# A change to a kernel

A Trainium2 kernel in Tile. Each change is traced through the code before it is run; then its result is given, and at the end why.

## The inputs

From the reference program:

~~~python
kernel_name = 'mk_sandwich_d1_jaxref_r8_fc04b2'
~~~

The reference program's inputs, by name, type and shape:

~~~text
L0_attn_hidden_states: float32 [4, 512, 256]
L0_attn_in_proj_w: float32 [1024, 256]
L0_attn_conv_w: float32 [512, 4]
L0_attn_conv_b: float32 [512]
L0_attn_x_proj_w: float32 [48, 512]
L0_attn_dt_proj_w: float32 [512, 16]
L0_attn_dt_proj_b: float32 [512]
L0_attn_A: float32 [512, 16]
L0_attn_D: float32 [512]
L0_attn_out_proj_w: float32 [256, 512]
L0_ffn_w_router: float32 [256, 16]
L0_ffn_we1: float32 [16, 256, 128]
L0_ffn_we3: float32 [16, 256, 128]
L0_ffn_we2: float32 [16, 128, 256]
L0_ffn_ws1: float32 [256, 512]
L0_ffn_ws3: float32 [256, 512]
L0_ffn_ws2: float32 [512, 256]
~~~

## The kernel

This version passes the check below. Parts that the changes do not touch are left out, as marked.

~~~python
from contextlib import ExitStack
import concourse.bass as bass
import concourse.tile as tile
from concourse import mybir
from concourse.bass import ts
from concourse.masks import make_identity
from concourse._compat import with_exitstack
F32 = mybir.dt.float32
AF = mybir.ActivationFunctionType
ALU = mybir.AluOpType
AX = mybir.AxisListType
P = 128
B, L, D = 4, 512, 256
DI = 512
NS = 16
R = 16
KC = 4
E, H, HS = 16, 128, 512
TOPK = 4
EPS = 1e-5
CD = D // P
CI = DI // P
U = 256
NU = U // P
UB = L // U
N = B * UB
SS = 4
CS = P // SS
SG = NS // SS
CG = P // CS
NJ = 2
CP = CG // NJ
CSL = SG * CP
SLOTS = CI * CSL
YS = 2 * CP
FR = 42
START = 16
CH = HS // H
EX = CH + E
EB = 2
NB = EX // EB
MS = R + 1 + 2 * NS
RINGS = dict(
    x=3, xr=2, xn=1, xn_t=3, xp=3, sig=2, xt=4, gate=2, ssm=2, dt=1, u=2, mv=6, rstd=6,
    tail=4, bt=2, ct=2, xg=2, rep=3, delta=3, h=3, dbx=3, hc=11, yg=2, o=1, xn2=1, xn_t2=2, lg=2,
    cw=2, cw_t=1, w13=3, w2=4, cwb=4, th=2, g=3, q=2, res=1, f=1, y=1, h1=1, h3=1, po=1,
)
SHIFTS = dict(
# ... lines 49 to 71 left out
PATIENCE = dict(
# ... lines 73 to 95 left out
GROUPS = dict(
    fA=(1, "x stats rstd norm transpose evict"),
    fB=(1, "pad0 in tail conv sigmoid silu xg0"),
    fC=(1, "x_proj ssm store_bc dt softplus inputs rep"),
    fD=(1, "gin gsig gate xg1"),
    exps=(SLOTS, "exps"),
# ... lines 102 to 120 left out
GROUP_OF = {kind: (g, per) for g, (per, kinds) in GROUPS.items() for kind in kinds.split()}
def shift_of(name):
    kind = name[0] + str(name[2]) if name[0] == "xg" else name[0]
    g, per = GROUP_OF[kind]
    n = name[1] // per
    return SHIFTS[g][n] if g in SHIFTS else 0.0, PATIENCE[g][n] if g in PATIENCE else 0.1
class Plan:
    ACROSS = {
# ... lines 129 to 134 left out
    OTHER = dict(PE=0.15, DVE=0.15, ACT=0.15, POOL=0.15, SP=0.1)
    LAND, RATE = 2.5, 250.0
    TILED, SWITCH = ("sum", "conv", "x_proj", "dt"), 0.1
    BUSY = dict(POOL=5.35, ACT=0.35, SP=6.0)
    def __init__(self, bufs):
        self.bufs, self.tasks, self.names, self.users = bufs, [], {}, {}
    def add(self, name, eng, dur, rank, fn, deps=(), alloc=(), uses=(), kb=0, done=None):
        shift, patience = shift_of(name)
        rank += shift
# ... lines 144 to 153 left out
    def order(self):
        free, landed, was_tiled = dict(self.BUSY), 0.0, False
        filled = {ring: [] for ring in self.bufs}
        waits = {}
        after = {}
# ... lines 159 to 164 left out
        def seen(d, t):
            across = self.ACROSS[d["eng"]]
            return d["done"] if d["done"] is not None else d["end"] + across.get(t["eng"], self.OTHER[d["eng"]])
        def start(t):
            at = free.get(t["eng"], 0.0)
            for d in t["deps"]:
                at = max(at, seen(d, t))
            for ring, _ in t["alloc"]:
                if len(filled[ring]) >= self.bufs[ring]:
                    for d in self.users[filled[ring][-self.bufs[ring]]]:
                        if "end" not in d:
                            return None
                        if d["eng"] != t["eng"]:
                            at = max(at, seen(d, t))
            return at
        while ready:
            first = [t for t in ready if t["done"] is not None]
            if first:
                t = first[0]
                at = 0.0
            else:
                can = [(at, t) for t in ready for at in (start(t),) if at is not None]
                soonest, t = min(can, key=lambda c: (c[0], c[1]["rank"]))
                at, t = min(
                    (c for c in can if c[1]["eng"] == t["eng"] and c[0] <= soonest + c[1]["patience"]),
                    key=lambda c: (c[1]["rank"], c[1]["at"]),
                )
            ready.remove(t)
            for ring, key in t["alloc"]:
                filled[ring].append(key)
            t["start"] = at
            t["end"] = at + t["dur"]
            if t["eng"] == "PE":
                tiled = t["name"][0] in self.TILED
                t["end"] += self.SWITCH * (tiled != was_tiled)
                was_tiled = tiled
            if t["done"] is not None:
                t["end"] = t["done"]
            else:
                free[t["eng"]] = t["end"]
            if t["kb"] and t["done"] is None:
                landed = max(landed, t["end"]) + t["kb"] / self.RATE
                t["end"] = landed + self.LAND
            if t["done"] is None:
                out.append(t)
            for d in after.get(t["at"], ()):
                waits[d["at"]] -= 1
                if not waits[d["at"]]:
                    ready.append(d)
        left = [t["name"] for t in self.tasks if "end" not in t]
        assert not left, left[:20]
        return out
@with_exitstack
def mamba_then_moe(ctx: ExitStack, tc: tile.TileContext, a: dict, out: bass.AP):
    nc = tc.nc
    V, S, G, T = nc.vector, nc.scalar, nc.gpsimd, nc.tensor
    PSUM = bass.MemoryType.PSUM
    ctx.enter_context(tc.manual_schedule())
    const = ctx.enter_context(tc.tile_pool(name="const", bufs=1))
    stat = ctx.enter_context(tc.tile_pool(name="stat", bufs=6))
    work = ctx.enter_context(tc.tile_pool(name="work", bufs=1))
    dram = ctx.enter_context(tc.tile_pool(name="dram", bufs=N, space=bass.MemoryType.DRAM))
    ps_e = ctx.enter_context(tc.tile_pool(name="ps_e", bufs=RINGS["h"], space=PSUM))
    ps = ctx.enter_context(tc.tile_pool(name="ps", bufs=1, space=PSUM))
    x_in = a["x"].rearrange("b (h i p) d -> p (b h) i d", p=P, i=NU)
    out_v = out.rearrange("b (h i p) d -> p (b h) i d", p=P, i=NU)
    xs, xr = {}, {}
    def load_x(n, what=xs, nm="x"):
        what[n] = work.tile([P, NU, D], F32, name=nm, bufs=RINGS[nm])
        nc.sync.dma_start(out=what[n], in_=x_in[:, n])
    xs[0] = work.tile([P, NU, D], F32, name="x", bufs=3)
    nc.sync.dma_start(out=xs[0][:, 0], in_=x_in[:, 0, 0])
    nc.scalar.dma_start(out=xs[0][:, 1], in_=x_in[:, 0, 1])
    w_in = const.tile([P, CD, 2 * DI], F32, name="w_in")
    w_in_v = a["w_in"].rearrange("(k p) e -> p k e", p=P)
    nc.scalar.dma_start(out=w_in[:, :, 0:DI], in_=w_in_v[:, :, 0:DI])
    chan = const.tile([P, CI, KC + 2], F32, name="chan")
    nc.sync.dma_start(out=chan, in_=a["chan"].rearrange("(c p) k -> p c k", p=P))
    w_x = const.tile([P, CI, P // 2], F32, name="w_x")
    nc.sync.dma_start(out=w_x, in_=a["w_x"].rearrange("(c p) k -> p c k", p=P))
    one_row = const.tile([P, 1], F32, name="one_row")
    nc.sync.dma_start(out=one_row, in_=a["one_row"])
    w_dt = const.tile([P, DI], F32, name="w_dt")
    for h in range(2):
        nc.sync.dma_start(out=w_dt[h * P // 2 : h * P // 2 + R + 1, :], in_=a["w_dt"])
    a_rep = const.tile([P, CI, SG, CG], F32, name="a_rep")
    nc.sync.dma_start(out=a_rep, in_=a["a_rep"])
    nc.scalar.dma_start(out=w_in[:, :, DI:], in_=w_in_v[:, :, DI:])
    rsel = work.tile([P, CG, P], F32, name="w2", bufs=4)
    nc.sync.dma_start(out=rsel, in_=a["rsel"])
    for n in range(1, 3):
        load_x(n)
    w_out = const.tile([P, CI, D], F32, name="w_out")
    nc.sync.dma_start(out=w_out, in_=a["w_out"].rearrange("(c p) d -> p c d", p=P))
    w_r = const.tile([P, CD, E], F32, name="w_r")
    nc.sync.dma_start(out=w_r, in_=a["w_router"].rearrange("(k p) e -> p k e", p=P))
    ident = const.tile([P, P], F32, name="ident")
    make_identity(nc, ident)
    mhalf = const.tile([P, NU], F32, name="mhalf")
    G.memset(mhalf, -0.5)
    zero = const.tile([P, 1], F32, name="zero")
    G.memset(zero, 0.0)
    spare = const.tile([P, 1], F32, name="spare")
    S.activation(spare, zero, AF.Exp)
    def warm(n, bank):
        t = ps.tile([P, P], F32, name=bank)
        for _ in range(n):
            T.matmul(t, ident, ident, start=True, stop=True)
    warm(20, "f")
    sel = const.tile([P, CS], F32, name="sel")
    V.tensor_reduce(sel, ident.rearrange("p (m s) -> p m s", s=SS), AX.X, ALU.add)
    hb = const.tile([P, CI], F32, name="hb")
    V.tensor_scalar(hb, chan[:, :, KC], 0.5, None, ALU.mult)
    ident2 = const.tile([P, P // 2], F32, name="ident2")
    V.tensor_tensor(ident2, ident[:, : P // 2], ident[:, P // 2 :], ALU.add)
    taps = const.tile([P, CI, KC, P // 2], F32, name="taps")
    def make_taps():
        for c in range(CI):
            for k in range(KC):
                V.tensor_scalar_mul(taps[:, c, k, :], ident2, chan[:, c, k : k + 1])
    carry = const.tile([P, CI, SG, CG], F32, name="carry")
    conv_b = [chan[:, c, KC : KC + 1] for c in range(CI)]
    d_skip = [chan[:, c, KC + 1 : KC + 2] for c in range(CI)]
    def stats_of(t):
        st = stat.tile([P, 2, 3], F32, name="st", bufs=RINGS["mv"])
        V.bn_stats(st.rearrange("p i k -> p (i k)"), t.rearrange("p i d -> p d i"))
        return st
    def rstd_of(st, eps=EPS):
        rstd = stat.tile([P, NU], F32, name="rstd")
        off = stat.tile([P, NU], F32, name="off")
        G.tensor_scalar(rstd, st[:, :, 2], 1.0 / D, eps, ALU.mult, ALU.add)
        G.tensor_scalar(off, st[:, :, 1], -1.0, None, ALU.mult)
        G.tensor_tensor(rstd, rstd, mhalf, ALU.pow)
        G.tensor_tensor(off, off, rstd, ALU.mult)
        return off, rstd
    def normalize(dst, srcs, mr):
        for i, s in enumerate(srcs):
            S.activation(
                dst[:, i, :], s, AF.Identity, bias=mr[0][:, i : i + 1], scale=mr[1][:, i : i + 1]
            )
    def tiles_of(t):
        return [t[:, i, :] for i in range(NU)]
    plan = Plan(RINGS)
    add = plan.add
    live, q = {}, {}
    tails = {}
    for n in range(N):
        live[n] = {}
    reps, xgs, ygs, deltas, expo, dbxs, hcs, ys = {}, {}, {}, {}, {}, {}, {}, {}
    def ring(pool, shape, nm):
        return pool.tile(shape, F32, name=nm, bufs=RINGS[nm])
    def new_dram(n):
        u = live[n]
        u["xg"] = dram.tile([CI, P, 2, U], F32, name="xg")
        u["bc"] = dram.tile([2, SS, SG, U], F32, name="bc")
        u["rep"] = dram.tile([CI, P, 2, U], F32, name="rep")
    def to_xg(n, w, m, t):
        nc.sync.dma_start(out=live[n]["xg"][ts(m, 2), :, w].rearrange("j p t -> p j t"), in_=t)
    def to_rep(n, m, w, t):
        nc.sync.dma_start(out=live[n]["rep"][ts(m, 2), :, w].rearrange("j p t -> p j t"), in_=t)
    def in_proj(n, m, bank):
        t = q["in", n, m] = ps.tile([P, 2, U], F32, name=bank)
        for j in range(2):
            for k in range(CD):
                T.matmul(
                    t[:, j, :], w_in[:, k, ts(2 * m + j, P)], q["xn_t", n][:, k, :],
                    start=k == 0, stop=k == CD - 1,
                )
    def conv(n, m, banks):
        t = q["conv", n, m] = [ps.tile([P, U], F32, name=b) for b in banks]
        q["sig", n, m] = ring(work, [P, 2, U], "sig")
        q["xt", n, m] = ring(work, [P, 2, U], "xt")
        half = [slice(r * P // 2, (r + 1) * P // 2) for r in range(2)]
        for k in range(KC):
            for j in range(2):
                for r in range(2):
                    T.matmul(
                        t[j][half[r ^ j], :], taps[half[r], 2 * m + j, k, :],
                        q["pad", n, m][half[r], j, k : k + U], start=k == 0, stop=k == KC - 1,
                    )
    def sigmoid(n, m):
        t = q["sig", n, m]
        for j in range(2):
            S.activation(
                t[:, j, :], q["conv", n, m][j], AF.Tanh,
                scale=0.5, bias=hb[:, 2 * m + j : 2 * m + j + 1],
            )
        S.activation(t, t, AF.Copy, scale=0.5, bias=0.5)
    def silu(n, m):
        t = q["xt", n, m]
        for j in range(2):
            V.scalar_tensor_tensor(
                t[:, j, :], q["conv", n, m][j], conv_b[2 * m + j], q["sig", n, m][:, j, :],
                ALU.add, ALU.mult,
            )
    def x_proj(n, bank, between=lambda c: None):
        t = q["x", n] = ps.tile([P, U // 2], F32, name=bank)
        q["ssm", n] = ring(work, [P, U // 2], "ssm")
        for c in range(CI):
            for h in range(2):
                T.matmul(
                    t[ts(h, P // 2), :], w_x[:, c, :], q["xt", n, c // 2][:, c % 2, ts(h, U // 2)],
                    start=c == 0, stop=c == CI - 1,
                )
            if c % 2:
                between(c)
    def ssm(n):
        S.activation(q["ssm", n], q["x", n], AF.Identity, bias=one_row)
    def store_bc(n):
        dst = live[n]["bc"].rearrange("w s g t -> (w s g) t")
        for h in range(2):
            src = q["ssm", n][h * P // 2 + R + 1 : h * P // 2 + MS, :]
            nc.sync.dma_start(out=dst[:, ts(h, U // 2)], in_=src)
    def dt_proj(n, banks):
        t = q["dt", n] = [ps.tile([P, CI, U // 2], F32, name=b) for b in banks]
        q["sp", n] = ring(work, [P, CI, U], "dt")
        for c in range(CI):
            for h in range(2):
                rows = slice(h * P // 2, h * P // 2 + R + 1)
                T.matmul(
                    t[h][:, c, :], w_dt[rows, ts(c, P)], q["ssm", n][rows, :], start=True, stop=True
                )
    def softplus(n):
        for h in range(2):
            S.activation(q["sp", n][:, :, ts(h, U // 2)], q["dt", n][h], AF.Softplus)
    def load_bc(n):
        for w, nm in enumerate(("bt", "ct")):
            t = live[n][nm] = ring(work, [P, SG, U], nm)
            src = live[n]["bc"][w].rearrange("s g t -> s (g t)").partition_broadcast(CS)
            nc.sync.dma_start(out=t.rearrange("p g t -> p (g t)"), in_=src)
    def load_rep(i):
        t = reps[i] = ring(work, [P, CG, 2, U], "rep")
        for g in range(CG):
            src = live[i // CI]["rep"][i % CI, ts(g, CS)].rearrange("p w t -> p (w t)")
            nc.sync.dma_start(
                out=t[:, g].rearrange("p w t -> p (w t)"),
                in_=src.unsqueeze(1).to_broadcast([CS, SS, 2 * U]),
            )
    def place(k):
        return k // SLOTS, k // CSL % CI, k // CP % SG, k % CP
    def exps(k):
        n, c, g, p = place(k)
        h = expo[k] = ps_e.tile([P, NJ, U], F32, name="h")
        dt = reps[n * CI + c]
        for j in range(NJ):
            m = NJ * p + j
            S.activation(h[:, j, :], dt[:, m, 0, :], AF.Exp, scale=a_rep[:, c, g, m : m + 1])
        for j in range(1, NJ):
            S.copy(h[:, j, 0:1], zero)
    def inputs_of(k, parts=1):
        n, c, g, _ = place(k)
        t = dbxs[k // CP] = ring(work, [P, CG, U], "dbx")
        bt = live[n]["bt"][:, g, :].unsqueeze(1).to_broadcast([P, CG, U])
        for i in range(parts):
            m = ts(i, CG // parts)
            G.tensor_tensor(t[:, m], reps[n * CI + c][:, m, 1, :], bt[:, m], ALU.mult)
        if n % UB:
            G.tensor_tensor(t[:, :, 0], t[:, :, 0], deltas[n * CI + c][:, g, :], ALU.add)
    def first():
        st = stats_of(xs[0])
        rstd = stat.tile([P, NU], F32, name="rstd")
        G.tensor_scalar(rstd, st[:, :, 2], 1.0 / D, EPS, ALU.mult, ALU.add)
        G.tensor_tensor(rstd, rstd, mhalf, ALU.pow)
        xn = ring(work, [P, NU, D], "xn")
        for i in range(NU):
            V.tensor_scalar(
                xn[:, i, :], xs[0][:, i, :], st[:, i, 1:2], rstd[:, i : i + 1],
                ALU.subtract, ALU.mult,
            )
        xn_t = q["xn_t", 0] = ring(work, [P, CD, U], "xn_t")
        for k, nm in enumerate(("f", "h1")):
            t = ps.tile([P, U], F32, name=nm)
            for i in range(NU):
                T.transpose(t[:, ts(i, P)], xn[:, i, ts(k, P)], ident)
            (V.tensor_copy if k else S.copy)(xn_t[:, k, :], t)
        make_taps()
        for m in range(2):
            in_proj(0, m, ("h3", "y")[m])
        for m in range(2):
            xp = q["pad", 0, m] = ring(work, [P, 2, KC - 1 + U], "xp")
            G.memset(xp[:, :, 0 : KC - 1], 0.0)
            copy = V.tensor_copy if m else S.copy
            copy(xp[:, :, KC - 1 :], q["in", 0, m])
            t = tails[1, m] = ring(stat, [P, 2, KC - 1], "tail")
            copy(t, q["in", 0, m][:, :, U - KC + 1 :])
        for m in range(2):
            conv(0, m, (("po", "f"), ("h1", "h3"))[m])
        for m in range(2):
            sigmoid(0, m)
        for m in range(2):
            silu(0, m)
        S.activation(spare, zero, AF.Softplus)
        x_proj(0, "y", lambda c: warm(5 - c, "f"))
        ssm(0)
        store_bc(0)
        rp = reps[0] = ring(work, [P, CG, 2, U], "rep")
        us = [ring(work, [P, 2, U], "u") for m in range(2)]
        dt_proj(0, ("po", "h1"))
        warm(4, "f")
        softplus(0)
        dt = [q["sp", 0][:, ts(m, 2), :] for m in range(2)]
        load_bc(0)
        G.tensor_tensor(us[0][:, 0, :], dt[0][:, 0, :], q["xt", 0, 0][:, 0, :], ALU.mult)
        banks = iter("f h3 y po".split())
        spread = {}
        for h in range(2):
            for w, src in enumerate((dt[0][:, 0, :], us[0][:, 0, :])):
                t = spread[h, w] = ps.tile([P, 2, U], F32, name=next(banks))
                for j in range(2):
                    T.matmul(t[:, j, :], rsel[:, 2 * h + j, :], src, start=True, stop=True)
        for h in range(2):
            for w in range(2):
                V.tensor_copy(rp[:, ts(h, 2), w, :], spread[h, w])
        for i in range(2):
            exps(i)
        inputs_of(0, 2)
        G.tensor_tensor(us[0][:, 1, :], dt[0][:, 1, :], q["xt", 0, 0][:, 1, :], ALU.mult)
        for w, t in enumerate((dt, us)):
            nc.sync.dma_start(out=live[0]["rep"][1, :, w], in_=t[0][:, 1, :])
        load_rep(1)
        inputs_of(CP)
        G.tensor_tensor(us[1], dt[1], q["xt", 0, 1], ALU.mult)
        live[0]["dt and u"] = dt[1], us[1]
    for n in range(N):
        new_dram(n)
    first()
    def did(name, alloc=(), uses=(), eng="SP", end=0.0):
        add(name, eng, 0.0, -1.0, None, (), alloc, uses, done=end)
    did(("x", 0), [("x", ("x", 0))])
    for n in range(1, 3):
        did(("x", n), [("x", ("x", n))])
    did(("evict", 0), [("xn_t", ("xn_t", 0))], eng="ACT")
    for m in range(2):
        did(("tail", 0, m), [("tail", ("tail", 1, m))], eng="ACT")
        did(("silu", 0, m), [("xt", ("xt", 0, m))], eng="DVE")
        did(("inputs", 0, m), [("u", ("u", 0, m))], eng="POOL", end=5.35)
    did(("softplus", 0), [("dt", ("sp", 0))], eng="ACT")
    for w in range(2):
        did(("rep", 0, 0, w), (), [("sp", 0), ("u", 0, 0)], end=6.0)
        add(("rep", 0, 1, w), "SP", 0.6, 3.0 + w, lambda w=w: to_rep(0, 1, w, live[0]["dt and u"][w]),
            [("inputs", 0, 1)] if w else [], (), [("u", 0, 1) if w else ("sp", 0)], 256)
    for m in range(2):
        add(("xg", 0, 0, m), "SP", 0.9, 4.0 + m, lambda m=m: to_xg(0, 0, m, q["xt", 0, m]),
            (), (), [("xt", 0, m)], 256)
    did(("bc", 0), [("bt", ("bt", 0)), ("ct", ("ct", 0))])
    for i in range(2):
        did(("reps", i), [("rep", ("rep", i))])
    for i in range(2):
        did(("exps", i), [("h", ("h", i))], [("rep", 0)], eng="ACT")
        did(("dbx", i), [("dbx", ("dbx", i))], [("rep", 0), ("bt", 0)], eng="POOL")
    HOME = {2: ("h1", "h3")}
    def front(n, at, over):
        banks = HOME.get(n, ("f", "h3"))
        bank = banks[0]
        count = [0]
        def rank():
            count[0] += 1
            return at + over * count[0] / 48
        def key(nm, *m):
            return (nm, n) + m
        def once(name, eng, dur, fn, deps=(), alloc=(), uses=(), kb=0):
            prev = (name[0], n - 1) + name[2:]
            deps = list(deps) + ([prev] if prev in plan.names else [])
            add(name, eng, dur, rank(), fn, deps, alloc, uses, kb)
        mine = {}
        def bank_of(m):
            return banks[m] if 0 < n < 4 else bank
        def banked(name, dur, fn, deps, uses, readers):
            once(name, "PE", dur, fn, deps, [(bank_of(name[2]), ("bank", name))], uses)
        if n:
            if n > 2:
                once(key("x"), "SP", 0.5, lambda: load_x(n), (), [("x", key("x"))], (), 256)
            def stats():
                mine["mv"] = stats_of(xs[n])
            def rstd():
                mine["mr"] = rstd_of(mine["mv"])
            def norm():
                mine["xn"] = ring(work, [P, NU, D], "xn")
                normalize(mine["xn"], tiles_of(xs[n]), mine["mr"])
            def transpose():
                t = mine["t"] = ps.tile([P, CD, U], F32, name=bank)
                q["xn_t", n] = ring(work, [P, CD, U], "xn_t")
                for k in range(CD):
                    for i in range(NU):
                        T.transpose(t[:, k, ts(i, P)], mine["xn"][:, i, ts(k, P)], ident)
            def evict():
                S.copy(q["xn_t", n], mine["t"])
# ... lines 552 to 561 left out
            def pad0(m):
                xp = q["pad", n, m] = ring(work, [P, 2, KC - 1 + U], "xp")
                if n % UB:
                    G.tensor_copy(xp[:, :, 0 : KC - 1], tails.pop((n, m)))
                else:
                    G.memset(xp[:, :, 0 : KC - 1], 0.0)
            def pad(m):
                S.copy(q["pad", n, m][:, :, KC - 1 :], q["in", n, m])
                if (n + 1) % UB:
                    t = tails[n + 1, m] = ring(stat, [P, 2, KC - 1], "tail")
                    S.copy(t, q["in", n, m][:, :, U - KC + 1 :])
# ... lines 573 to 584 left out
            for m in range(2):
                once(key("conv", m), "PE", 1.89, lambda m=m: conv(n, m, banks), [("tail", n, m)],
                     [(b, ("bank", key("conv", m), b)) for b in banks] + [("sig", key("sig", m)), ("xt", key("xt", m))],
                     [key("xp", m)])
                held = [("bank", key("conv", m), b) for b in banks]
                once(key("sigmoid", m), "ACT", 1.4, lambda m=m: sigmoid(n, m), [key("conv", m)],
                     (), held + [key("sig", m)])
                once(key("silu", m), "DVE", 0.78, lambda m=m: silu(n, m), [key("sigmoid", m)],
                     (), held + [key("sig", m), key("xt", m)])
                once(key("xg", 0, m), "SP", 0.6, lambda m=m: to_xg(n, 0, m, q["xt", n, m]),
                     [key("silu", m)], (), [key("xt", m)], 256)
            def inputs(m):
                t = mine["u", m] = ring(work, [P, 2, U], "u")
                G.tensor_tensor(t, q["sp", n][:, ts(m, 2), :], q["xt", n, m], ALU.mult)
            once(key("x_proj"), "PE", 1.02, lambda: x_proj(n, bank), [key("silu", 1), key("silu", 0)],
                 [(bank, ("bank", key("x_proj"))), ("ssm", key("ssm"))], [key("xt", 0), key("xt", 1)])
            once(key("ssm"), "ACT", 0.27, lambda: ssm(n), [key("x_proj")], (),
                 [("bank", key("x_proj")), key("ssm")])
            once(key("store_bc"), "SP", 0.4, lambda: store_bc(n), [key("ssm")], (), [key("ssm")], 32)
            held = [("bank", key("dt"), b) for b in banks]
            once(key("dt"), "PE", 1.09, lambda: dt_proj(n, banks), [key("ssm")],
                 [(b, ("bank", key("dt"), b)) for b in banks] + [("dt", key("sp"))], [key("ssm")])
            once(key("softplus"), "ACT", 3.55, lambda: softplus(n), [key("dt")], (), held + [key("sp")])
            for m in range(2):
                once(key("inputs", m), "POOL", 1.23, lambda m=m: inputs(m), [key("softplus")],
                     [("u", key("u", m))], [key("sp"), key("xt", m)])
                once(key("rep", m, 0), "SP", 0.6, lambda m=m: to_rep(n, m, 0, q["sp", n][:, ts(m, 2), :]),
                     [key("softplus")], (), [key("sp")], 256)
                once(key("rep", m, 1), "SP", 0.6, lambda m=m: to_rep(n, m, 1, mine["u", m]),
                     [key("inputs", m)], (), [key("u", m)], 256)
        def gate_in(m):
            in_proj(n, 2 + m, bank_of(m))
            mine["gsig", m] = ring(work, [P, 2, U], "sig")
            mine["gate", m] = ring(work, [P, 2, U], "gate")
        def gate_sigmoid(m):
            t = mine["gsig", m]
            S.activation(t, q["in", n, 2 + m], AF.Tanh, scale=0.5)
        def gate(m):
            V.scalar_tensor_tensor(
                mine["gate", m], mine["gsig", m], 1.0, q["in", n, 2 + m], ALU.add, ALU.mult
            )
        for m in range(2):
            once(key("gin", m), "PE", 1.73, lambda m=m: gate_in(m), [key("evict")],
                 [(bank_of(m), ("bank", key("gin", m))), ("sig", key("gsig", m)), ("gate", key("gate", m))],
                 [key("xn_t")])
            once(key("gsig", m), "ACT", 0.49, lambda m=m: gate_sigmoid(m), [key("gin", m)],
# ... lines 631 to 640 left out
    def decay0(i):
        t = deltas[i] = ring(stat, [P, SG, CG], "delta")
        dt0 = reps[i][:, :, 0, 0].unsqueeze(1).to_broadcast([P, SG, CG])
        G.tensor_tensor(t, a_rep[:, i % CI], dt0, ALU.mult)
    def decay1(i):
        S.activation(deltas[i], deltas[i], AF.Exp)
    def delta(i):
        G.tensor_tensor(deltas[i], deltas[i], carry[:, i % CI], ALU.mult)
    def scan(k):
        n, c, g, p = place(k)
        h, dbx = expo[k], dbxs[k // CP]
        flat = h.rearrange("p j t -> p (j t)")
        V.tensor_tensor_scan(
            flat, flat, dbx[:, ts(p, NJ), :].rearrange("p j t -> p (j t)"), 0.0, ALU.mult, ALU.add
        )
    def times_c(k):
        n, c, g, p = place(k)
        hc = hcs[k] = ring(work, [P, NJ, U], "hc")
        ct = live[n]["ct"][:, g, :].unsqueeze(1).to_broadcast([P, NJ, U])
        V.tensor_tensor(hc, expo[k], ct, ALU.mult)
    def keep(k):
        n, c, g, p = place(k)
        S.copy(carry[:, c, g, ts(p, NJ)], expo[k][:, :, U - 1])
    def sum_y(k0):
        for k in range(k0, k0 + YS):
            n, c, g, p = place(k)
            if k % CSL == 0:
                ys[n, c] = ps.tile([P, U], F32, name="y")
            for j in range(NJ):
                m = NJ * p + j
                T.matmul(
                    ys[n, c][m * CS : (m + 1) * CS, :], sel, hcs[k][:, j, :],
                    start=g == 0, stop=g == SG - 1,
                )
    def load_xg(i):
        xgs[i] = ring(work, [P, 2, U], "xg")
        nc.sync.dma_start(out=xgs[i], in_=live[i // CI]["xg"][i % CI])
    def close(n, c):
        xg = xgs[n * CI + c]
        V.scalar_tensor_tensor(xg[:, 0, :], xg[:, 0, :], d_skip[c], ys[n, c], ALU.mult, ALU.add)
    def gated_y(n, c):
        xg = xgs[n * CI + c]
        if c % 2 == 0:
            ygs[n, c // 2] = ring(work, [P, 2, U], "yg")
        G.tensor_tensor(ygs[n, c // 2][:, c % 2, :], xg[:, 0, :], xg[:, 1, :], ALU.mult)
    for k in range(N * SLOTS):
        n, c, g, p = place(k)
        i = n * CI + c
        if k % SLOTS == 0 and n:
            add(("bc", n), "SP", 1.2, k - 14, lambda n=n: load_bc(n), [("store_bc", n), ("bc", n - 1)],
                [("bt", ("bt", n)), ("ct", ("ct", n))], (), 1024)
        if k % CSL == 0:
            if i > 1:
# ... lines 694 to 710 left out
        if k % CP == 0 and d > 1:
            add(("dbx", d), "POOL", 2.58 if n % UB else 2.32, k - 3, lambda k=k: inputs_of(k),
                [("reps", i), ("bc", n), ("dbx", d - 1)] + ([("delta", i)] if n % UB else []),
                [("dbx", ("dbx", d))], [("rep", i), ("bt", n)] + ([("delta", i)] if n % UB else []))
        add(("scan", k), "DVE", 1.13, k, lambda k=k: scan(k), [("exps", k), ("dbx", d)], (),
            [("h", k), ("dbx", d)])
# ... lines 717 to 735 left out
    def chain(n):
        z = {}
        bank = "f" if n else "h1"
# ... lines 739 to 741 left out
        def step(nm, eng, dur, fn, deps=(), alloc=(), uses=(), kb=0):
            count[0] += 1
            prev = [(nm, n - 1)] if n else []
            add((nm, n), eng, dur, base + 0.05 * count[0], fn, list(deps) + prev, alloc, uses, kb)
        def own(nm):
            return (nm, n)
        def out_proj(h):
            if h == 0:
                z["o"] = ps.tile([P, NU, D], F32, name=bank)
            for i in range(NU):
                for c in range(2 * h, 2 * h + 2):
                    T.matmul(
                        z["o"][:, i, :], ygs[n, h][:, c % 2, ts(i, P)], w_out[:, c, :],
                        start=c == 0 and i == 0, stop=c == CI - 1, skip_group_check=True,
                    )
        def stats1():
            z["mv"] = stats_of(z["o"])
        def rstd1(eps):
            z["mr"] = rstd_of(z["mv"], eps)
        def norm1():
            z["on"] = ring(work, [P, NU, D], "o")
            normalize(z["on"], tiles_of(z["o"]), z["mr"])
        def add1():
            G.tensor_tensor(xr[n], xr[n], z["on"], ALU.add)
        def stats2():
            z["mv"] = stats_of(xr[n])
        def norm2():
            z["xn"] = ring(work, [P, NU, D], "xn2")
            normalize(z["xn"], tiles_of(xr[n]), z["mr"])
        def transpose():
            t = z["t"] = ps.tile([P, CD, U], F32, name=bank)
            r["xn_t"] = ring(work, [P, CD, U], "xn_t2")
            for k in range(CD):
                for i in range(NU):
                    T.transpose(t[:, k, ts(i, P)], z["xn"][:, i, ts(k, P)], ident)
        def evict():
            S.copy(r["xn_t"], z["t"])
        def router():
            t = z["r"] = ps.tile([P, NU, E], F32, name=bank)
            for i in range(NU):
                for k in range(CD):
                    T.matmul(
                        t[:, i, :], r["xn_t"][:, k, ts(i, P)], w_r[:, k, :],
                        start=k == 0, stop=k == CD - 1,
                    )
        def row(t):
            return t.unsqueeze(2).to_broadcast([P, NU, E])
        def pads():
            z["lg"] = ring(stat, [P, NU, E + TOPK], "lg")
            G.memset(z["lg"][:, :, E:], -1.0)
        def logits():
            z["red"] = stat.tile([P, NU], F32, name="red", bufs=2)
            V.tensor_reduce(z["red"], z["r"], AX.X, ALU.max, negate=True)
        def exp():
            for i in range(NU):
                S.activation(z["lg"][:, i, 0:E], z["r"][:, i, :], AF.Exp, bias=z["red"][:, i : i + 1])
        def choose():
            lg = z["lg"]
            top = stat.tile([P, NU, 8], F32, name="top", bufs=2)
            z["rest"] = stat.tile([P, NU, E + TOPK], F32, name="rest", bufs=2)
            for i in range(NU):
                V.max(top[:, i, :], lg[:, i, 0:E])
            V.memset(top[:, :, TOPK:], -1.0)
            for i in range(NU):
                V.match_replace(z["rest"][:, i, :], top[:, i, :], lg[:, i, :], 0.0)
        def chosen():
            z["cw"] = ring(stat, [P, NU, E], "cw")
            G.tensor_tensor(z["cw"], z["lg"][:, :, 0:E], z["rest"][:, :, 0:E], ALU.subtract)
        def total():
            z["sum"] = stat.tile([P, NU], F32, name="sum", bufs=2)
            V.tensor_reduce(z["sum"], z["cw"], AX.X, ALU.add)
            V.reciprocal(z["sum"], z["sum"])
        def share():
            G.tensor_tensor(z["cw"], z["cw"], row(z["sum"]), ALU.mult)
        def turn():
            t = z["w"] = ps.tile([P, U], F32, name=bank)
            for i in range(NU):
                T.transpose(t[0:E, ts(i, P)], z["cw"][:, i, :], ident)
        def weigh():
            z["cw_t"] = ring(work, [E, U], "cw_t")
            S.mul(z["cw_t"], z["w"][0:E, :], 0.5 * TOPK / (TOPK + 1))
        def store_cw():
            r["cw"] = dram.tile([E, U], F32, name="cwd")
            nc.sync.dma_start(out=r["cw"], in_=z["cw_t"])
        add(("xr", n), "SP", 0.5, base - 6, lambda: load_x(n, xr, "xr"),
            [("xr", n - 1)] if n else [], [("xr", own("xr"))], (), 256)
# ... lines 828 to 853 left out
    def load_w(i):
        weights[i] = ring(work, [P, EB, 2 * D], "w13")
        nc.sync.dma_start(out=weights[i], in_=a["w13"][i % NB])
    def load_w2(i):
        weights2[i] = ring(work, [P, EB, D], "w2")
        nc.sync.dma_start(out=weights2[i], in_=a["w2"][i % NB])
    def load_cw(i):
        n, m = divmod(i, NB)
        t = cws[i] = ring(work, [P, EB, U], "cwb")
        src = routed[n]["cw"][ts(m - CH // EB, EB), :].partition_broadcast(P)
        nc.sync.dma_start(out=t, in_=src)
    def hidden(i, w, nm):
        t = hid[i, w] = ps.tile([P, EB, U], F32, name=nm)
        x = routed[i // NB]["xn_t"]
        for j in range(EB):
            for k in range(CD):
                T.matmul(
                    t[:, j, :], weights[i][:, j, ts(CD * w + k, P)], x[:, k, :],
                    start=k == 0, stop=k == CD - 1,
                )
    def act(i):
        th = hid[i, "th"] = ring(work, [P, EB, U], "th")
        S.activation(th, hid[i, 0], AF.Tanh, scale=0.5)
        t = gs[i] = ring(work, [P, EB, U], "g")
        if i % NB < CH // EB:
            S.mul(t, hid[i, 0], 0.5 / (TOPK + 1))
        else:
            S.copy(t, hid[i, 0])
    def weighted(i):
        G.tensor_tensor(gs[i], gs[i], cws[i], ALU.mult)
    def gated(i):
        t = hid[i, "q"] = ring(work, [P, EB, U], "q")
        V.scalar_tensor_tensor(t, hid[i, "th"], 1.0, hid[i, 1], ALU.add, ALU.mult)
    def product(i):
        G.tensor_tensor(gs[i], gs[i], hid[i, "q"], ALU.mult)
    def down(i):
        n, m = divmod(i, NB)
        if m == 0:
            acc[n] = ps.tile([P, NU, D], F32, name="po")
        for j in range(EB):
            for t in range(NU):
                T.matmul(
                    acc[n][:, t, :], gs[i][:, j, ts(t, P)], weights2[i][:, j, :],
                    start=m == 0 and j == 0 and t == 0, stop=m == NB - 1 and j == EB - 1,
                    skip_group_check=True,
                )
    def experts(n):
        z = {}
        r = routed[n]
        for m in range(NB):
# ... lines 904 to 914 left out
            add(("act", i), "ACT", 0.96, at - 4, lambda i=i: act(i), [("h1", i)],
                [("th", ("th", i)), ("g", ("g", i))], [("h1b", i)])
            add(("h3", i), "PE", 1.73, at + 2 * third, lambda i=i: hidden(i, 1, "h3"),
                [("h1", i)] + before("h3"), [("h3", ("h3b", i))], [("xn_t2", n), ("w13", i)])
            add(("gated", i), "DVE", 0.595, at - 4, lambda i=i: gated(i), [("h3", i), ("act", i)],
                [("q", ("q", i))], [("th", i), ("h3b", i)])
            ready = [("gated", i)]
            if m >= CH // EB:
# ... lines 923 to 932 left out
        def finish():
            z["o"] = ring(work, [P, NU, D], "res")
            S.copy(z["o"], acc[n])
        def stats():
            z["mv"] = stats_of(z["o"])
        def rstd():
            z["mr"] = rstd_of(z["mv"])
        def norm():
            normalize(z["o"], tiles_of(z["o"]), z["mr"])
        def plus():
            G.tensor_tensor(z["o"], z["o"], xr[n], ALU.add)
        def store():
            nc.sync.dma_start(out=out_v[:, n], in_=z["o"])
        def last_rstd():
            st = z["mv"]
            z["rstd"] = stat.tile([P, NU], F32, name="rstd")
            G.tensor_scalar(z["rstd"], st[:, :, 2], 1.0 / D, EPS, ALU.mult, ALU.add)
            G.tensor_tensor(z["rstd"], z["rstd"], mhalf, ALU.pow)
        def last_norm():
            z["o"] = ring(work, [P, NU, D], "res")
            for i in range(NU):
                V.tensor_scalar(
                    z["o"][:, i, :], acc[n][:, i, :], z["mv"][:, i, 1:2], z["rstd"][:, i : i + 1],
                    ALU.subtract, ALU.mult,
                )
        def last_plus(i):
            G.tensor_tensor(z["o"][:, i, :], z["o"][:, i, :], xr[n][:, i, :], ALU.add)
        def last_store(i):
            (S if i else nc.sync).dma_start(out=out_v[:, n, i, :], in_=z["o"][:, i, :])
        at = SLOTS * (n + 2) + START
        if n == N - 1:
            z["o"] = None
            add(("fstats", n), "DVE", 0.6, at, lambda: z.update(mv=stats_of(acc[n])),
                [("down", n * NB + NB - 1)], [("mv", ("mv3", n))], [("po", n)])
            add(("frstd", n), "POOL", 0.95, at, last_rstd, [("fstats", n)],
                [("rstd", ("rstd3", n))], [("mv3", n)])
            add(("fnorm", n), "DVE", 0.65, at, last_norm, [("frstd", n)],
                [("res", ("res", n))], [("mv3", n), ("rstd3", n), ("po", n)])
            for i in range(NU):
                add(("fadd", n, i), "POOL", 0.62, at, lambda i=i: last_plus(i), [("fnorm", n)], (),
                    [("res", n), ("xr", n)])
                add(("fstore", n, i), "ACT" if i else "SP", 0.5, at, lambda i=i: last_store(i),
                    [("fadd", n, i)], (), [("res", n)], 128)
            return
        add(("fin", n), "ACT", 0.48, at - 4, finish, [("down", n * NB + NB - 1)], [("res", ("res", n))],
            [("po", n)])
        add(("fstats", n), "DVE", 0.61, at, stats, [("fin", n)], [("mv", ("mv3", n))], [("res", n)])
        add(("frstd", n), "POOL", 1.4, at, rstd, [("fstats", n)], [("rstd", ("rstd3", n))], [("mv3", n)])
        add(("fnorm", n), "ACT", 1.0, at, norm, [("frstd", n)], (), [("rstd3", n), ("res", n)])
        add(("fadd", n), "POOL", 1.23, at, plus, [("fnorm", n)], (), [("res", n), ("xr", n)])
        add(("fstore", n), "SP", 0.5, at, store, [("fadd", n)], (), [("res", n)], 256)
    for n in range(N):
        chain(n)
        experts(n)
    end, early = 0.0, True
    for t in plan.order():
        if t["eng"] == "PE":
            early = early and t["name"] != ("down", 0)
            spare_n = int((t["start"] - end - 0.4) / 0.22)
            if early and spare_n > 1:
                warm(spare_n, "po")
            end = t["end"]
        t["fn"]()
def kernel(**inputs):
    import numpy as np
    import concourse.bacc as bacc
    from concourse.bass_utils import run_bass_kernel_spmd
    v = {k: np.asarray(x) for k, x in inputs.items()}
    m, f = "L0_attn_", "L0_ffn_"
    order = np.arange(DI).reshape(CI, 2, P // 2)
    order[1::2] = order[1::2, ::-1]
    order = order.reshape(DI)
    w_in = v[m + "in_proj_w"]
    w_in = np.concatenate([w_in[:DI], w_in[DI:][order]])
    w_x = v[m + "x_proj_w"][:, order]
    arrays = {
        "x": v[m + "hidden_states"],
        "w_in": w_in.T,
        "w_x": np.concatenate(
            [w_x[:R], np.zeros((1, DI), np.float32)]
            + [w.reshape(SG, SS, DI).transpose(1, 0, 2).reshape(NS, DI)
               for w in (w_x[R : R + NS], w_x[R + NS :])]
            + [np.zeros((P // 2 - MS, DI), np.float32)]
        ).T,
        "one_row": np.tile(np.eye(P // 2, 1, -R, dtype=np.float32), (2, 1)),
        "w_dt": np.concatenate([v[m + "dt_proj_w"].T, v[m + "dt_proj_b"][None]])[:, order],
        "w_out": v[m + "out_proj_w"].T[order],
        "a_rep": v[m + "A"][order].reshape(CI, CG, CS, SG, SS).transpose(2, 4, 0, 3, 1).reshape(P, CI, SG, CG),
        "chan": np.concatenate(
            [
                v[m + "conv_w"],
                v[m + "conv_b"][order, None],
                v[m + "D"][order, None],
            ],
            axis=1,
        ),
    }
    p = np.arange(P)
    arrays["rsel"] = (
        np.arange(P)[:, None, None] == CS * np.arange(CG)[:, None] + p // SS
    ).astype(np.float32)
    arrays["w_router"] = v[f + "w_router"]
    def up(w, ws):
        w = np.concatenate([ws.reshape(D, CH, H).transpose(1, 0, 2), w])
        return w.reshape(EX, CD, P, H).transpose(0, 2, 1, 3).reshape(EX, P, CD * H)
    w13 = np.concatenate([up(v[f + "we1"], v[f + "ws1"]), up(v[f + "we3"], v[f + "ws3"])], axis=2)
    w2 = np.concatenate([v[f + "ws2"].reshape(CH, H, D), v[f + "we2"]])
    arrays["w13"] = w13.reshape(NB, EB, P, 2 * D).transpose(0, 2, 1, 3)
    arrays["w2"] = w2.reshape(NB, EB, P, D).transpose(0, 2, 1, 3)
    arrays = {k: np.ascontiguousarray(x) for k, x in arrays.items()}
    nc = bacc.Bacc("TRN2", target_bir_lowering=False, num_devices=1)
    aps = {
        k: nc.dram_tensor(f"in_{k}", x.shape, mybir.dt.from_np(x.dtype), kind="ExternalInput").ap()
        for k, x in arrays.items()
    }
    out = nc.dram_tensor("out_x", (B, L, D), F32, kind="ExternalOutput").ap()
    with tile.TileContext(nc) as tc:
        mamba_then_moe(tc, aps, out)
    r = run_bass_kernel_spmd(nc, [{f"in_{k}": x for k, x in arrays.items()}], core_ids=[0])
    return r.results[0]["out_x"]
~~~

## The check

Each version is built for the chip and then run in the instruction-level simulator with its race detector on. The run must end, and the outputs must be finite and agree with the reference within bounds. A version can fail by a data race, a semaphore race, a deadlock, NaN or inf, wrong values, a read of memory that it has not written, or a refusal by the build. The simulator fills memory that was never written with NaN and refuses most reads of bytes that still belong to an earlier tile. Tile gives a tile its slot at its first write; tiles of one tag take their slots in the order in which the code first writes them, while other ready work may be reordered; a deadlock over slots is found when the kernel is built.

## Change 1, to the kernel above

~~~diff
--- before.py
+++ after.py
@@ -252,6 +252,8 @@
     nc.scalar.dma_start(out=w_in[:, :, DI:], in_=w_in_v[:, :, DI:])
     rsel = work.tile([P, CG, P], F32, name="w2", bufs=4)
     nc.sync.dma_start(out=rsel, in_=a["rsel"])
+    bsel = work.tile([P, 2, P], F32, name="q", bufs=RINGS["q"])
+    nc.sync.dma_start(out=bsel, in_=a["bsel"])
     for n in range(1, 3):
         load_x(n)
     w_out = const.tile([P, CI, D], F32, name="w_out")
@@ -411,10 +413,10 @@
             S.activation(h[:, j, :], dt[:, m, 0, :], AF.Exp, scale=a_rep[:, c, g, m : m + 1])
         for j in range(1, NJ):
             S.copy(h[:, j, 0:1], zero)
-    def inputs_of(k, parts=1):
+    def inputs_of(k, parts=1, b=None):
         n, c, g, _ = place(k)
         t = dbxs[k // CP] = ring(work, [P, CG, U], "dbx")
-        bt = live[n]["bt"][:, g, :].unsqueeze(1).to_broadcast([P, CG, U])
+        bt = (live[n]["bt"][:, g, :] if b is None else b).unsqueeze(1).to_broadcast([P, CG, U])
         for i in range(parts):
             m = ts(i, CG // parts)
             G.tensor_tensor(t[:, m], reps[n * CI + c][:, m, 1, :], bt[:, m], ALU.mult)
@@ -449,10 +451,14 @@
             copy(t, q["in", 0, m][:, :, U - KC + 1 :])
         for m in range(2):
             conv(0, m, (("po", "f"), ("h1", "h3"))[m])
-        for m in range(2):
-            sigmoid(0, m)
-        for m in range(2):
-            silu(0, m)
+        sigmoid(0, 0)
+        silu(0, 0)
+        sig = q["sig", 0, 1]
+        for j in range(2):
+            S.activation(sig[:, j, :], q["conv", 0, 1][j], AF.Tanh, scale=0.5, bias=hb[:, 2 + j : 3 + j])
+        V.tensor_scalar(sig[:, 0, :], sig[:, 0, :], 0.5, 0.5, ALU.mult, ALU.add)
+        S.activation(sig[:, 1, :], sig[:, 1, :], AF.Copy, scale=0.5, bias=0.5)
+        silu(0, 1)
         S.activation(spare, zero, AF.Softplus)
         x_proj(0, "y", lambda c: warm(5 - c, "f"))
         ssm(0)
@@ -460,7 +466,12 @@
         rp = reps[0] = ring(work, [P, CG, 2, U], "rep")
         us = [ring(work, [P, 2, U], "u") for m in range(2)]
         dt_proj(0, ("po", "h1"))
-        warm(4, "f")
+        b0 = ps.tile([P, U], F32, name="f")
+        for h in range(2):
+            T.matmul(b0[:, ts(h, U // 2)], bsel[:, h, :], q["ssm", 0], start=True, stop=True)
+        first_b = ring(work, [P, U], "th")
+        V.tensor_copy(first_b, b0)
+        warm(2, "y")
         softplus(0)
         dt = [q["sp", 0][:, ts(m, 2), :] for m in range(2)]
         load_bc(0)
@@ -477,7 +488,7 @@
                 V.tensor_copy(rp[:, ts(h, 2), w, :], spread[h, w])
         for i in range(2):
             exps(i)
-        inputs_of(0, 2)
+        inputs_of(0, 2, first_b)
         G.tensor_tensor(us[0][:, 1, :], dt[0][:, 1, :], q["xt", 0, 0][:, 1, :], ALU.mult)
         for w, t in enumerate((dt, us)):
             nc.sync.dma_start(out=live[0]["rep"][1, :, w], in_=t[0][:, 1, :])
@@ -1031,6 +1042,8 @@
     arrays["rsel"] = (
         np.arange(P)[:, None, None] == CS * np.arange(CG)[:, None] + p // SS
     ).astype(np.float32)
+    row = np.arange(P)[:, None, None] - (R + 1) - P // 2 * np.arange(2)[:, None]
+    arrays["bsel"] = (row == SG * (p % SS)).astype(np.float32)
     arrays["w_router"] = v[f + "w_router"]
     def up(w, ws):
         w = np.concatenate([ws.reshape(D, CH, H).transpose(1, 0, 2), w])
~~~

### Trace

1. The diff, in order.
   - A `bsel` tile `[P, 2, P]` in `work` under tag `"q"` (`bufs=RINGS["q"]`, 2), and one DMA into it on the sync queue.
   - `inputs_of` takes `b`, a replacement for `live[n]["bt"][:, g, :]`.
   - In `first()`, `sigmoid`/`silu` become m=0 first, then an inline m=1 whose final affine is split between DVE (j=0) and ACT (j=1).
   - `warm(4, "f")` gives way to `b0` in PSUM tag `"f"`, two matmuls, `first_b` under tag `"th"`, a DVE copy and `warm(2, "y")`.
   - `inputs_of(0, 2, first_b)`.
   - Host array `bsel`.

2. Who fills `bsel`, and does its shape fit? `row` is (128,1,1) − 17 − 64·(2,1), so (128,2,1). Compared with `SG * (p % SS)` of shape (128,), it gives (128,2,128), which is `[P, 2, P]`. `p = np.arange(P)` stands above. The cast is float32, and `aps` is built from every entry of `arrays`, so `a["bsel"]` exists. The DMA writes all 128 partitions and both planes before any matmul reads them, and Tile orders that read after the landing. The numpy name `row` lives in `kernel()`, away from the helper `row(t)` in `chain`.

3. Tag `"q"` is later used by `gated` as `[P, EB, U]`, 2 KiB per partition; `bsel` is 1 KiB. A tag's slots take the largest size, so no space is added. `Plan` never records `bsel` in its `q` ring: can this deadlock? `bsel` takes one slot. The first `gated` tile takes the other, and the second needs `bsel`'s slot, whose last reader is the matmul for h=1 inside `first()`. That matmul is issued before any planned task, and it waits only on `bsel`, `ssm` and bank `"f"`. None of these depends on a later `gated`, so the slot comes free.

4. Tag `"th"`, 2 slots, is the same question for `first_b` (`[P, U]`, 1 KiB against 2 KiB). Its last reader is the second half of `inputs_of(0, 2, first_b)` on GpSimd. `act` tiles come from the planned tasks, after `first()`. The second of them may wait for that GpSimd read, which waits on `first_b` and `reps[0]`, both produced in `first()`. The plan's missing entry alters estimated times only; Tile's own release holds the bytes.

5. The split sigmoid. The old m=1 had `bias=hb[:, 2 * m + j : 2 * m + j + 1]`, i.e. columns 2 and 3; the new `hb[:, 2 + j : 3 + j]` gives 2 for j=0 and 3 for j=1. `Tanh` writes both halves of `sig`. DVE then makes half 0 into 0.5·t + 0.5, and ACT does the same to half 1 with `AF.Copy, scale=0.5, bias=0.5`. Input and output coincide exactly in both, so no shifted overlap arises. `silu(0, 1)` reads both halves after both writers.
   - DVE order is now silu(0,0), the affine, silu(0,1); ACT order is m=0 tanh and copy, m=1 tanh, the copy. ACT never waits on the DVE affine, and DVE waits on ACT results issued earlier in the code. No cycle forms.
   - The immediates 0.5 and 0.5 with SBUF operands are ordinary for `tensor_scalar`.

6. Does bank `"f"` hand over cleanly? Its users in turn are: the first transpose, `conv(0, 0)` j=1, the warm tiles inside `x_proj`, `b0`, then `spread[0, 0]`. The conv tile's last readers are `sigmoid(0,0)` and `silu(0,0)`, both earlier. Warm tiles have PE writers only. `b0` has one reader, `V.tensor_copy(first_b, b0)`, so `spread[0, 0]` must wait for that copy. The copy comes before the `spread` copies on DVE and needs only `b0`, so the wait ends. DVE reads `"f"` while PE may run `warm(2, "y")`, a different bank.

7. `warm(2, "y")` takes the bank that held `q["x", 0]`. Its reader is `ssm(0)`, and `b0` already needs `q["ssm", 0]`, so that read is met first. The third spread entry also uses `"y"`, after the unread warm tile, in PE order. `"po"` and `"h1"` stay with `dt_proj` until `softplus(0)`, as the lines for `spread` require.

8. The two `b0` matmuls write columns 0..127 and 128..255 of one bank, each with `start=True, stop=True`. The Trainium skill's PSUM page says a first matmul clears has-written bits over the bank, not data. No second matmul accumulates on the first half, so it survives. Output is 256 fp32, 1 KiB, within the bank.

9. Could an unwritten partition of `ssm` enter the 128-row contraction as NaN times zero? `x_proj` writes `t[ts(h, P // 2), :]` for h=0 and 1, with 64 weight columns each, hence partitions 0..127 and all 128 columns. `ssm(n)` writes the whole tile. Rows 49..63 of each half come from the zero padding of `w_x` and `one_row`, giving 0. All rows are written and finite, so zeros in `bsel` cancel cleanly.

10. Are the selected values the right ones? B rows are ordered s·SG + g from row R+1 = 17, by `reshape(SG, SS, DI).transpose(1, 0, 2)`. For k=0, `place` gives g=0, so partition p needs row 17 + 4·(p % 4).
    - p=0, h=0: k=17, B with s=0.
    - p=5, h=0: k=21, s=1.
    - p=127, h=1: k = 17+64+12 = 93, s=3 in the upper half.
    
    `load_bc` broadcasts the s axis CS times with s inner, so partition p carries s = p % SS there too. `store_bc` puts half h at `ts(h, U // 2)`, exactly `b0[:, ts(h, U // 2)]`. The values match.

11. `first_b` is a tile passed straight to `unsqueeze(1)`; `row(t)` does the same with tile `z["sum"]`. `[P, U]` becomes `[P, 4, 256]`, and `bt[:, m]` takes two groups per part. GpSimd sees only SBUF operands: the copy out of PSUM is on DVE. `inputs_of(CP)` keeps `b=None` and reads the DMA-loaded `bt`, whose `load_bc(0)` remains.

12. The removed `warm(4, "f")` carried no result and no needed wait. The bodies of `add`, `chain`, `experts`, `front` and `order` are partly left out, but the changed names are not seen to enter them other than as rings q and th.

13. Forecast: the riskiest new access is `spread[0, 0]` overwriting bank `"f"` after `b0`. It is closed by the tracked read in `V.tensor_copy(first_b, b0)`, which precedes every dependent on DVE. Layout and slot reuse also close, so the version is expected to pass.

Verdict before the run: it passes the check (chance of passing: 92 in 100).

### Result

The version passed the check. It also gave the right result on a Trainium2 chip.

## Why change 1 passed

A near version failed with a data race:

~~~text
PsumBankConflict: PSUM bank conflict (core 0): PE WRITE(f_307) and the earlier PE WRITE(f_307) both use PSUM bank 3, partitions 0-31, and nothing orders them: the earlier instruction is PE instruction #87 and engine PE is only synchronized with PE instructions through #78. PSUM collision: two Tensor Engine matmuls from different row tiles (stationary operands at SBUF partitions 0 and 64, tiling mode 64x128) write the same PSUM bank quadrant (partitions 0-127 and 0-127) without ordering. The PE array runs different row tiles of one tiling mode concurrently; on trn2 this is NRT error 1004 (PSUM_COLLISION) at 4 or more fp32 columns per matmul and silently wrong sums at 1-2 columns.
[cut]
~~~

From that version to this one:

~~~diff
--- before.py
+++ after.py
@@ -253,5 +253,5 @@
     rsel = work.tile([P, CG, P], F32, name="w2", bufs=4)
     nc.sync.dma_start(out=rsel, in_=a["rsel"])
-    bsel = work.tile([P, P], F32, name="q", bufs=RINGS["q"])
+    bsel = work.tile([P, 2, P], F32, name="q", bufs=RINGS["q"])
     nc.sync.dma_start(out=bsel, in_=a["bsel"])
     for n in range(1, 3):
@@ -469,6 +469,5 @@
         b0 = ps.tile([P, U], F32, name="f")
         for h in range(2):
-            rows = slice(h * P // 2, h * P // 2 + MS)
-            T.matmul(b0[:, ts(h, U // 2)], bsel[rows, :], q["ssm", 0][rows, :], start=True, stop=True)
+            T.matmul(b0[:, ts(h, U // 2)], bsel[:, h, :], q["ssm", 0], start=True, stop=True)
         first_b = ring(work, [P, U], "th")
         V.tensor_copy(first_b, b0)
@@ -1044,6 +1043,6 @@
         np.arange(P)[:, None, None] == CS * np.arange(CG)[:, None] + p // SS
     ).astype(np.float32)
-    row = np.arange(P)[:, None] % (P // 2) - (R + 1)
-    arrays["bsel"] = ((row >= 0) & (row == SG * (p % SS))).astype(np.float32)
+    row = np.arange(P)[:, None, None] - (R + 1) - P // 2 * np.arange(2)[:, None]
+    arrays["bsel"] = (row == SG * (p % SS)).astype(np.float32)
     arrays["w_router"] = v[f + "w_router"]
     def up(w, ws):
~~~

The easiest place to break is the pair of matmuls that fill `b0` in bank `"f"`. The near version cut both operands with `rows = slice(h * P // 2, h * P // 2 + MS)`, so h=0 used SBUF partitions 0 to 48 and h=1 used 64 to 112. Those are two row tiles, both writing partitions 0-127 of one bank. The message says exactly this: stationary operands at partitions 0 and 64, mode 64x128, same bank, nothing orders them. Disjoint columns do not help. The Trainium skill's PSUM page gives the same rule: different row tiles may not write one bank × quadrant at once.

The passing version writes `bsel[:, h, :], q["ssm", 0]`: the full 128-row contraction for both h, so there is one row tile and PE program order suffices. The half is chosen by zeros in `bsel`, now `[P, 2, P]`, with `- P // 2 * np.arange(2)[:, None]` on the host. All of `ssm` is written, and its rows 49 to 63 of each half are 0, so zero weights meet finite numbers.

`dt_proj` also uses row halves, but `t[h]` puts them in separate banks. `conv` writes `half[r ^ j]`, so its row tiles reach different quadrants. The near version was not run on a chip.

The trace in hindsight. The outcome was right, but the decisive risk was not named. Step 8 checked the two `b0` matmuls for has-written bits and for fit within the bank. Nothing was asked about row tiles; step 9's "128-row contraction" holds the fact that makes them safe, used there only for NaN. The riskiest access in step 13, `spread[0, 0]` over `b0`, is guarded by the tracked copy, but it is not where the near version broke.

Step 6 is false in "Its users in turn are: the first transpose": `warm(20, "f")` uses bank `"f"` before it. Steps 9 and 10 recount correctly: 17, 21, 93 and rows 49 to 63.

The result settles the slot doubts of steps 3 and 4. Step 12 rested on left-out lines.

To carry over. When a change adds matmuls that write one PSUM bank, compare the start partitions and row counts of their stationary operands: different row tiles of one tiling mode writing the same bank quadrants without ordering collide even at disjoint columns, while full 128-row operands stay in one row tile.
